# Retimed RMSNorm stages, deferred modulation work and a reordered start-up in a fused conditional transformer block

A Trainium2 kernel in Tile, reviewed for correctness before it was run.

## The reference

~~~python
import numpy as np
import jax
import jax.numpy as jnp
def _softmax(x, axis=-1):
    return jax.nn.softmax(x, axis=axis)
def _gelu(x):
    return jax.nn.gelu(x, approximate=True)
def _silu(x):
    return jax.nn.silu(x)
def _sigmoid(x):
    return jax.nn.sigmoid(x)
def _layernorm(x, axis=-1, eps=1e-05):
    m = jnp.mean(x, axis=axis, keepdims=True)
    v = jnp.var(x, axis=axis, keepdims=True)
    return (x - m) / jnp.sqrt(v + eps)
def _scatter_add(tgt, idx, src, axis=0):
    return tgt.at[idx].add(src)
def _segment_sum(src, seg, n):
    return jax.ops.segment_sum(src, seg, n)
kernel_name = 'mk_cond_resid_d1_seqx_r2_696c7f'
def setup_inputs(seed: int=0):
    np.random.seed(seed)
    _w = jnp.asarray
    def _rec_inputs():
        import jax
        import jax.numpy as jnp
        _rk = jax.random.key(seed)
        x = 7.22e-05 + 1 * jax.random.normal(jax.random.fold_in(_rk, 1), (4, 1024, 512), jnp.float32)
        _lenS = 1024 - jax.random.randint(jax.random.fold_in(_rk, 7), (4,), 0, max(1, 1024 // 4) + 1, jnp.int32)
        _lenS2 = 1024 - jax.random.randint(jax.random.fold_in(_rk, 8), (4,), 0, max(1, 1024 // 4) + 1, jnp.int32)
        cond_256 = 0.000887014 + 1.03683 * jax.random.normal(jax.random.fold_in(_rk, 11), (4, 128), jnp.float32)
        return (x, cond_256)
    x, cond_256 = _rec_inputs()
    def _L0_cond_setup():
        import jax, jax.numpy as jnp
        import numpy as np
        D_MODEL = 512
        D_T = 128
        N_HEADS = 16
        HIDDEN = 4 * D_MODEL
        EPS = 1e-06
        def _tc_rmsnorm(x, t, gw, gb, bw, bb):
            g = (t @ gw.T + gb)[:, None, :]
            b = (t @ bw.T + bb)[:, None, :]
            inv_rms = jax.lax.rsqrt(jnp.mean(x * x, axis=-1, keepdims=True) + EPS)
            return g * x * inv_rms + b
        def _attention(x, Wq, Wk, Wv, Wo):
            B, L, D = x.shape
            H = N_HEADS
            dh = D // H
            scale = np.sqrt(dh).astype(np.float32)
            q = (x @ Wq.T).reshape(B, L, H, dh)
            k = (x @ Wk.T).reshape(B, L, H, dh)
            v = (x @ Wv.T).reshape(B, L, H, dh)
            attn = jnp.einsum('blhd,bmhd->bhlm', q, k) / scale
            p = jax.nn.softmax(attn, axis=-1)
            o = jnp.einsum('bhlm,bmhd->blhd', p, v).reshape(B, L, D)
            return o @ Wo.T
        def _swiglu(x, gate_w, hid_w, out_w):
            return jax.nn.silu(x @ gate_w.T) * (x @ hid_w.T) @ out_w.T
        key = jax.random.key(seed)
        ks = jax.random.split(key, 20)
        B, L = (8, 512)
        s_d = 1.0 / np.sqrt(D_MODEL)
        s_t = 1.0 / np.sqrt(D_T)
        s_h = 1.0 / np.sqrt(HIDDEN)
        return {'x': jax.random.normal(ks[0], (B, L, D_MODEL), jnp.float32), 't': jax.random.normal(ks[1], (B, D_T), jnp.float32), 'Wq': jax.random.normal(ks[2], (D_MODEL, D_MODEL), jnp.float32) * s_d, 'Wk': jax.random.normal(ks[3], (D_MODEL, D_MODEL), jnp.float32) * s_d, 'Wv': jax.random.normal(ks[4], (D_MODEL, D_MODEL), jnp.float32) * s_d, 'Wo': jax.random.normal(ks[5], (D_MODEL, D_MODEL), jnp.float32) * s_d, 'g1w': jax.random.normal(ks[6], (D_MODEL, D_T), jnp.float32) * s_t, 'g1b': jnp.ones((D_MODEL,), jnp.float32), 'b1w': jax.random.normal(ks[7], (D_MODEL, D_T), jnp.float32) * s_t, 'b1b': jnp.zeros((D_MODEL,), jnp.float32), 'g2w': jax.random.normal(ks[8], (D_MODEL, D_T), jnp.float32) * s_t, 'g2b': jnp.ones((D_MODEL,), jnp.float32), 'b2w': jax.random.normal(ks[9], (D_MODEL, D_T), jnp.float32) * s_t, 'b2b': jnp.zeros((D_MODEL,), jnp.float32), 'gate_w': jax.random.normal(ks[10], (HIDDEN, D_MODEL), jnp.float32) * s_d, 'hid_w': jax.random.normal(ks[11], (HIDDEN, D_MODEL), jnp.float32) * s_d, 'out_w': jax.random.normal(ks[12], (D_MODEL, HIDDEN), jnp.float32) * s_h}
    _L0_cond_all = _L0_cond_setup()
    _L0_cond_in = {k: v for k, v in _L0_cond_all.items() if k in ('Wq', 'Wk', 'Wv', 'Wo', 'g1w', 'g1b', 'b1w', 'b1b', 'g2w', 'g2b', 'b2w', 'b2b', 'gate_w', 'hid_w', 'out_w')}
    del _L0_cond_all
    return {'x': x, 'cond_256': cond_256, 'L0_cond_Wq': _L0_cond_in['Wq'], 'L0_cond_Wk': _L0_cond_in['Wk'], 'L0_cond_Wv': _L0_cond_in['Wv'], 'L0_cond_Wo': _L0_cond_in['Wo'], 'L0_cond_g1w': _L0_cond_in['g1w'], 'L0_cond_g1b': _L0_cond_in['g1b'], 'L0_cond_b1w': _L0_cond_in['b1w'], 'L0_cond_b1b': _L0_cond_in['b1b'], 'L0_cond_g2w': _L0_cond_in['g2w'], 'L0_cond_g2b': _L0_cond_in['g2b'], 'L0_cond_b2w': _L0_cond_in['b2w'], 'L0_cond_b2b': _L0_cond_in['b2b'], 'L0_cond_gate_w': _L0_cond_in['gate_w'], 'L0_cond_hid_w': _L0_cond_in['hid_w'], 'L0_cond_out_w': _L0_cond_in['out_w']}
def reference(x, cond_256, L0_cond_Wq, L0_cond_Wk, L0_cond_Wv, L0_cond_Wo, L0_cond_g1w, L0_cond_g1b, L0_cond_b1w, L0_cond_b1b, L0_cond_g2w, L0_cond_g2b, L0_cond_b2w, L0_cond_b2b, L0_cond_gate_w, L0_cond_hid_w, L0_cond_out_w):
    import jax
    import jax.numpy as jnp
    def _L0_cond_ref(x, t, Wq, Wk, Wv, Wo, g1w, g1b, b1w, b1b, g2w, g2b, b2w, b2b, gate_w, hid_w, out_w):
        import jax, jax.numpy as jnp
        import numpy as np
        D_MODEL = 512
        D_T = 128
        N_HEADS = 16
        HIDDEN = 4 * D_MODEL
        EPS = 1e-06
        def _tc_rmsnorm(x, t, gw, gb, bw, bb):
            g = (t @ gw.T + gb)[:, None, :]
            b = (t @ bw.T + bb)[:, None, :]
            inv_rms = jax.lax.rsqrt(jnp.mean(x * x, axis=-1, keepdims=True) + EPS)
            return g * x * inv_rms + b
        def _attention(x, Wq, Wk, Wv, Wo):
            B, L, D = x.shape
            H = N_HEADS
            dh = D // H
            scale = np.sqrt(dh).astype(np.float32)
            q = (x @ Wq.T).reshape(B, L, H, dh)
            k = (x @ Wk.T).reshape(B, L, H, dh)
            v = (x @ Wv.T).reshape(B, L, H, dh)
            attn = jnp.einsum('blhd,bmhd->bhlm', q, k) / scale
            p = jax.nn.softmax(attn, axis=-1)
            o = jnp.einsum('bhlm,bmhd->blhd', p, v).reshape(B, L, D)
            return o @ Wo.T
        def _swiglu(x, gate_w, hid_w, out_w):
            return jax.nn.silu(x @ gate_w.T) * (x @ hid_w.T) @ out_w.T
        x = x + _attention(_tc_rmsnorm(x, t, g1w, g1b, b1w, b1b), Wq, Wk, Wv, Wo)
        return x + _swiglu(_tc_rmsnorm(x, t, g2w, g2b, b2w, b2b), gate_w, hid_w, out_w)
    x = x + _L0_cond_ref(x, cond_256, L0_cond_Wq, L0_cond_Wk, L0_cond_Wv, L0_cond_Wo, L0_cond_g1w, L0_cond_g1b, L0_cond_b1w, L0_cond_b1b, L0_cond_g2w, L0_cond_g2b, L0_cond_b2w, L0_cond_b2b, L0_cond_gate_w, L0_cond_hid_w, L0_cond_out_w)
    return x
_drawn_inputs = setup_inputs
def setup_inputs(seed=0):
    import zlib
    import numpy as np
    out = dict(_drawn_inputs(seed))
    spreads = {'L0_cond_g1b': (1.0, 0.2),
     'L0_cond_b1b': (0.0, 0.1),
     'L0_cond_g2b': (1.0, 0.2),
     'L0_cond_b2b': (0.0, 0.1)}
    factors = {}
    for name, (base, spread) in spreads.items():
        noise = np.random.default_rng([zlib.crc32(name.encode()), seed]).standard_normal(out[name].shape)
        drawn = base * np.exp(spread * noise) if base else spread * noise
        out[name] = jnp.asarray(drawn.astype(out[name].dtype))
    for name, factor in factors.items():
        out[name] = (out[name] * factor).astype(out[name].dtype)
    return out
~~~

## The kernel before

This version passed the check below.

~~~python
import math
from collections import deque
from contextlib import ExitStack
import concourse.bass as bass
import concourse.tile as tile
from concourse import mybir
from concourse.masks import make_identity
from concourse._compat import with_exitstack
F32 = mybir.dt.float32
BF16 = mybir.dt.bfloat16
AF = mybir.ActivationFunctionType
ALU = mybir.AluOpType
AX = mybir.AxisListType
PSUM = bass.MemoryType.PSUM
P = 128
NB = 512
EPS = 1e-6
N_HEADS = 16
@with_exitstack
def tile_cond_transformer_block(
    ctx: ExitStack,
    tc: tile.TileContext,
    x: bass.AP,
    cond_t: bass.AP,
    mod_w: bass.AP,
    mod_b: bass.AP,
    kq_w: bass.AP,
    vo_w: bass.AP,
    gh_w: bass.AP,
    out_w: bass.AP,
    out: bass.AP,
):
    nc = tc.nc
    NBLK, _, C, _ = x.shape
    B = cond_t.shape[1]
    D = C * P
    NF = gh_w.shape[0]
    QB = NBLK // B
    L = QB * NB
    KT = L // P
    DH = D // N_HEADS
    HG = P // DH
    FG = 4
    HQ = 256
    QT = HQ // P
    UN = KT // 2
    RAW = 9
    PACE = 1.64
    SCALE = 1.0 / math.sqrt(DH)
    const = ctx.enter_context(tc.tile_pool(name="const", bufs=1))
    sb = ctx.enter_context(tc.tile_pool(name="sb", bufs=1))
    ps_sc = ctx.enter_context(tc.tile_pool(name="ps_sc", bufs=1, space=PSUM))
    ps_av = ctx.enter_context(tc.tile_pool(name="ps_av", bufs=1, space=PSUM))
    ps = ctx.enter_context(tc.tile_pool(name="ps", bufs=3, space=PSUM))
    ident = const.tile([P, P], F32, tag="ident", name="ident")
    make_identity(nc, ident)
    ident_bf = const.tile([P, P], BF16, tag="ident_bf", name="ident_bf")
    make_identity(nc, ident_bf)
    ones_mean = const.tile([P, P], F32, tag="ones_mean", name="ones_mean")
    nc.vector.memset(ones_mean, 1.0 / D)
    ones_sum = const.tile([P, DH], F32, tag="ones_sum", name="ones_sum")
    nc.vector.memset(ones_sum, 1.0)
    eps = const.tile([P, 1], F32, tag="eps", name="eps")
    nc.vector.memset(eps, EPS)
    NP = 3 * HG
    split = [const.tile([P, QT, P], BF16, tag=f"split{i}", name=f"split{i}") for i in range(2)]
    for t in split:
        nc.vector.memset(t, 0.0)
    pick = const.tile([NP, HG], F32, tag="pick", name="pick")
    nc.vector.tensor_reduce(pick, ident[:NP, :NP].rearrange("p (h i) -> p h i", i=3), AX.X, ALU.add)
    select = const.tile([NP, HG, P], BF16, tag="select", name="select")
    nc.vector.tensor_copy(select, pick.unsqueeze(2).to_broadcast([NP, HG, P]))
    mod = const.tile([P, 4 * C, B], F32, tag="mod", name="mod")
    condT = const.tile([P, B], F32, tag="condT", name="condT")
    modb = const.tile([P, 4 * C], F32, tag="modb", name="modb")
    modw = sb.tile([P, 4 * D], F32, tag="b", name="modw", bufs=2)
    nc.scalar.dma_start(out=condT, in_=cond_t)
    nc.scalar.dma_start(out=modb, in_=mod_b)
    for i in range(2):
        nc.scalar.dma_start(out=modw[:, i * 2 * D : (i + 1) * 2 * D], in_=mod_w[:, i * 2 * D : (i + 1) * 2 * D])
    kq_s = {(b, hg): tc.dram_tile([P, 2, L], F32, name=f"kqs{b}_{hg}") for b in range(B) for hg in range(C)}
    v_s = [tc.dram_tile([P, C, KT, P], F32, name=f"vs{b}") for b in range(B)]
    columns = [P]
    def mm(dst, w, moving, start: bool, stop: bool):
        n = columns[0]
        for k in range(0, P, n):
            nc.tensor.matmul(dst[k : k + n, :], w[:, k : k + n], moving, start=start, stop=stop)
    y, wkq, wv, wo, kq, v = {}, {}, {}, {}, {}, {}
    raw, rmax, shift, mT, av, acc, avs, oT = {}, {}, {}, {}, {}, {}, {}, {}
    x2, res, h, fw, ow = {}, {}, {}, {}, {}
    state = {}
    def norm_squares(dst, tag: str):
        total = None
        for c in range(C):
            sq = sb.tile([P, NB], F32, tag="t", name=f"sq{tag}_{c}", bufs=3)
            nc.scalar.activation(sq, dst[:, c, :], AF.Square)
            if c == 0:
                total = sb.tile([P, NB], F32, tag="tot", name=f"tot{tag}", bufs=1)
                first = sq
            elif c == 1:
                nc.gpsimd.tensor_tensor(total, first, sq, ALU.add)
            else:
                nc.gpsimd.tensor_tensor(total, total, sq, ALU.add)
        state[tag] = total
    def norm_root(tag: str):
        pm = ps.tile([P, NB], F32, tag="w", name=f"pm{tag}")
        mm(pm, ones_mean, state.pop(tag), True, True)
        inv = sb.tile([P, NB], F32, tag="inv", name=f"inv{tag}", bufs=1)
        nc.scalar.activation(inv, pm, AF.Sqrt, bias=eps)
        state[tag] = inv
    def norm_scale(dst, tag: str):
        inv = state.pop(tag)
        nc.vector.reciprocal(inv, inv)
        for c in range(C):
            nc.gpsimd.tensor_tensor(dst[:, c, :], dst[:, c, :], inv, ALU.mult)
    def norm_mod(which: int, b: int, dst, c: int):
        nc.scalar.activation(
            dst[:, c, :],
            dst[:, c, :],
            AF.Identity,
            bias=mod[:, (2 * which + 1) * C + c, b : b + 1],
            scale=mod[:, 2 * which * C + c, b : b + 1],
        )
    def norm_sum(dst, tag: str):
        pm = ps.tile([P, NB], F32, tag="w", name=f"pm{tag}")
        for c in range(C):
            sq = sb.tile([P, NB], F32, tag="t", name=f"sq{tag}_{c}", bufs=3)
            nc.scalar.activation(sq, dst[:, c, :], AF.Square)
            nc.tensor.matmul(pm, ones_mean, sq, start=(c == 0), stop=(c == C - 1))
        inv = sb.tile([P, NB], F32, tag="inv" if tag == "a0_0" else "tot", name=f"inv{tag}", bufs=1)
        nc.scalar.activation(inv, pm, AF.Sqrt, bias=eps)
        nc.vector.reciprocal(inv, inv)
        state[tag] = inv
    def norm_rest(which: int, b: int, dst, tag: str):
        inv = state.pop(tag)
        for c in range(C):
            nc.vector.tensor_tensor(dst[:, c, :], dst[:, c, :], inv, ALU.mult)
            norm_mod(which, b, dst, c)
    def load_y(b: int, half: int):
        t = sb.tile([P, C, NB], F32, tag="a", name=f"y{b}_{half}", bufs=3)
        for c in range(0, C, 1 if b == 0 else C):
            to = slice(c, c + 1 if b == 0 else C)
            nc.sync.dma_start(out=t[:, to, :], in_=x[b * QB + half][:, to, :])
        y[b, half] = t
    def load_wkq(hg: int):
        t = sb.tile([P, 2, C, P], F32, tag="fw", name=f"wkq{hg}", bufs=3)
        nc.sync.dma_start(out=t, in_=kq_w[hg])
        wkq[hg] = t
    def project_kq(b: int, hg: int, which: int, half: int):
        pp = ps.tile([P, NB], F32, tag="w", name=f"pkq{b}_{hg}_{which}_{half}")
        for c in range(C):
            mm(pp, wkq[hg][:, which, c, :], y[b, half][:, c, :], c == 0, c == C - 1)
        def evict():
            if (b, hg) == (0, 0) and (which, half) != (1, 1):
                at = which * L + half * NB
                t = kq[0][:, at : at + NB]
            else:
                t = sb.tile([P, NB], F32, tag="st", name=f"st{b}_{hg}_{which}_{half}", bufs=2)
            nc.scalar.activation(t, pp, AF.Copy, scale=SCALE if which else 1.0)
            nc.sync.dma_start(out=kq_s[b, hg][:, which, half * NB : (half + 1) * NB], in_=t)
        return evict
    def project_v(b: int, kt: int):
        half, col = divmod(kt * P, NB)
        pp = ps.tile([P, NB], F32, tag="w", name=f"pv{b}_{kt}")
        for c in range(C):
            mm(pp, y[b, half][:, c, col : col + P], wv[0][:, c, :], c == 0, c == C - 1)
        def evict():
            t = sb.tile([P, NB], F32, tag="st", name=f"sv{b}_{kt}", bufs=2)
            nc.scalar.copy(t, pp)
            nc.sync.dma_start(out=v_s[b][:, :, kt, :], in_=t.rearrange("p (a c) -> p a c", a=C))
        return evict
    def load_kq(m: int):
        n, hg = divmod(m, C)
        b, qb = divmod(n, QB)
        t = sb.tile([P, L + NB], F32, tag="kq", name=f"kq{m}", bufs=2)
        nc.sync.dma_start(out=t[:, :L], in_=kq_s[b, hg][:, 0, :])
        nc.sync.dma_start(out=t[:, L:], in_=kq_s[b, hg][:, 1, qb * NB : (qb + 1) * NB])
        kq[m] = t
    def load_v(m: int):
        n, hg = divmod(m, C)
        t = sb.tile([P, KT, P], F32, tag="v", name=f"v{m}", bufs=2)
        nc.sync.dma_start(out=t, in_=v_s[n // QB][:, hg, :, :])
        v[m] = t
    def scores(r: int):
        j, u = divmod(r, UN)
        m, qh = divmod(j, NB // HQ)
        t = kq[m]
        sc = ps_sc.tile([P, HG, 2, HQ], F32, tag="sc", name=f"sc{r}")
        q0 = L + qh * HQ
        for k in range(2):
            kt = 2 * u + k
            for i in range(HG):
                rows = slice(i * DH, (i + 1) * DH)
                nc.tensor.matmul(
                    sc[:, i, k, :], t[rows, kt * P : (kt + 1) * P], t[rows, q0 : q0 + HQ], start=True, stop=True
                )
        raw[r] = sb.tile([P, HG, 2, HQ], F32, tag="raw", name=f"raw{r}", bufs=RAW)
        state["sc", r] = sc
    def keep(r: int):
        nc.scalar.copy(raw[r], state.pop(("sc", r)))
    def running_max(r: int):
        j, u = divmod(r, UN)
        if u == 0:
            return
        if u == 1:
            rmax[j] = sb.tile([P, HG, 2, HQ], F32, tag="rmax", name=f"rmax{j}")
            nc.vector.tensor_tensor(rmax[j], raw[r - 1], raw[r], ALU.max)
        else:
            nc.vector.tensor_tensor(rmax[j], rmax[j], raw[r], ALU.max)
    def fold_max(j: int):
        t = rmax[j]
        nc.vector.tensor_tensor(t[:, :, 0, :], t[:, :, 0, :], t[:, :, 1, :], ALU.max)
    def max_T(j: int):
        pt = ps_sc.tile([P, HQ // P, HG, P], F32, tag="sc", name=f"mt{j}")
        for qt in range(HQ // P):
            for i in range(HG):
                nc.tensor.transpose(pt[:, qt, i, :], rmax[j][:, i, 0, qt * P : (qt + 1) * P], ident)
        state["mt", j] = pt
    def parts(j: int):
        top = sb.tile([P, HQ // P, HG], F32, tag="top", name=f"top{j}")
        nc.vector.tensor_reduce(top, state.pop(("mt", j)), AX.X, ALU.max)
        to = split[j % 2][:, :, :NP].rearrange("p a (h i) -> p a h i", i=3)
        nc.vector.tensor_scalar_mul(to[:, :, :, 0], top, -1.0)
        nc.vector.tensor_tensor(top, top, to[:, :, :, 0], ALU.add)
        nc.vector.tensor_scalar_mul(to[:, :, :, 1], top, -1.0)
        nc.vector.scalar_tensor_tensor(to[:, :, :, 2], top, -1.0, to[:, :, :, 1], ALU.mult, ALU.subtract)
    def parts_T(j: int):
        pt = ps.tile([P, HQ // P, P], BF16, tag="w", name=f"pt{j}")
        for qt in range(HQ // P):
            nc.tensor.transpose(pt[:, qt, :], split[j % 2][:, qt, :], ident_bf)
        mT[j] = sb.tile([NP, HQ], BF16, tag="mT", name=f"mT{j}", bufs=2)
        nc.scalar.copy(mT[j], pt[:NP, :, :].rearrange("p a b -> p (a b)"))
    def spread(j: int):
        shift[j] = sb.tile([P, HG, HQ], F32, tag="shift", name=f"shift{j}")
        t = mT.pop(j)
        for k in range(0, HG, 2):
            pp = ps.tile([P, 2, HQ], F32, tag="w", name=f"sp{j}_{k}")
            for i in range(2):
                nc.tensor.matmul(pp[:, i, :], select[:, k + i, :], t, start=True, stop=True)
            nc.scalar.copy(shift[j][:, k : k + 2, :], pp)
    def shifted(r: int):
        t = raw[r]
        nc.vector.tensor_tensor(
            t, t, shift[r // UN].unsqueeze(2).to_broadcast([P, HG, 2, HQ]), ALU.add
        )
    def exponential(r: int):
        nc.scalar.activation(raw[r], raw[r], AF.Exp)
    def weighted(r: int):
        j, u = divmod(r, UN)
        m = j // (NB // HQ)
        if u == 0:
            av[j] = ps_av.tile([P, HQ], F32, tag="av", name=f"av{j}")
        for k in range(2):
            kt = 2 * u + k
            for i in range(HG):
                nc.tensor.matmul(
                    av[j][i * DH : (i + 1) * DH, :],
                    v[m][:, kt, i * DH : (i + 1) * DH],
                    raw[r][:, i, k, :],
                    start=(kt == 0),
                    stop=(kt == KT - 1),
                )
    def accumulate(r: int):
        j, u = divmod(r, UN)
        if u == 0:
            acc[j] = raw[r]
        else:
            nc.gpsimd.dma_start(
                out=acc[j].rearrange("p h k q -> p (h k q)"),
                in_=raw[r].rearrange("p h k q -> p (h k q)"),
                accum_op=ALU.add,
            )
    def fold_sum(j: int):
        t = acc[j]
        nc.vector.tensor_tensor(t[:, :, 0, :], t[:, :, 0, :], t[:, :, 1, :], ALU.add)
    def take_av(j: int):
        avs[j] = sb.tile([P, HQ], F32, tag="avs", name=f"avs{j}", bufs=2)
        nc.scalar.copy(avs[j], av.pop(j))
    def sums(j: int):
        total = ps.tile([P, HQ], F32, tag="w", name=f"sum{j}")
        a = acc.pop(j)
        for i in range(HG):
            nc.tensor.matmul(total[i * DH : (i + 1) * DH, :], ones_sum, a[:, i, 0, :], start=True, stop=True)
        state["sum", j] = total
    def normalize(j: int):
        m, qh = divmod(j, NB // HQ)
        n, hg = divmod(m, C)
        rec = sb.tile([P, HQ], F32, tag="rec", name=f"rec{j}", bufs=2)
        nc.vector.reciprocal(rec, state.pop(("sum", j)))
        if qh == 0:
            oT[n, hg] = sb.tile([P, NB], F32, tag=f"oT{hg}", name=f"oT{m}")
        nc.gpsimd.tensor_tensor(oT[n, hg][:, qh * HQ : (qh + 1) * HQ], avs.pop(j), rec, ALU.mult)
    def load_res(n: int):
        res[n] = sb.tile([P, C, NB], F32, tag="b", name=f"res{n}", bufs=2)
        nc.sync.dma_start(out=res[n], in_=x[n])
    def project_out(n: int, d: int):
        if d == 0:
            x2[n] = sb.tile([P, C, NB], F32, tag="a", name=f"x2_{n}", bufs=3)
        if d % 2 == 0:
            wo[0] = sb.tile([P, C, 2 * P], F32, tag="fw", name=f"wo{n}_{d}", bufs=3)
            nc.sync.dma_start(out=wo[0], in_=vo_w[1][:, :, d * P : (d + 2) * P])
        pp = ps.tile([P, NB], F32, tag="w", name=f"po{n}_{d}")
        for c in range(C):
            mm(pp, wo[0][:, c, d % 2 * P : (d % 2 + 1) * P], oT[n, c], c == 0, c == C - 1)
        def evict():
            nc.vector.tensor_tensor(x2[n][:, d, :], pp, res[n][:, d, :], ALU.add)
            nc.gpsimd.tensor_tensor(res[n][:, d, :], res[n][:, d, :], x2[n][:, d, :], ALU.add)
        return evict
    def load_f(n: int, f: int):
        t = sb.tile([P, 2, C, P], F32, tag="fw", name=f"fw{n}_{f}", bufs=3)
        nc.sync.dma_start(out=t, in_=gh_w[f])
        fw[n, f] = t
        t = sb.tile([P, D], F32, tag="ow", name=f"ow{n}_{f}", bufs=FG + 1)
        nc.sync.dma_start(out=t, in_=out_w[f])
        ow[n, f] = t
    def hidden(n: int, f: int, a: int):
        if a == 0:
            load_f(n, f)
        pp = ps.tile([P, NB], F32, tag="w", name=f"ph{n}_{f}_{a}")
        for c in range(C):
            mm(pp, fw[n, f][:, a, c, :], x2[n][:, c, :], c == 0, c == C - 1)
        def evict():
            if a == 0:
                t = sb.tile([P, NB], F32, tag="t", name=f"t{n}_{f}", bufs=3)
                nc.scalar.activation(t, pp, AF.Tanh, scale=0.5)
                h[n, f] = sb.tile([P, NB], F32, tag="h", name=f"h{n}_{f}", bufs=FG + 1)
                nc.vector.scalar_tensor_tensor(h[n, f], t, 1.0, pp, ALU.add, ALU.mult)
            else:
                nc.vector.tensor_tensor(h[n, f], pp, h[n, f], ALU.mult)
        return evict
    def contract(n: int, g: int, d: int):
        pp = ps.tile([P, NB], F32, tag="w", name=f"pc{n}_{g}_{d}")
        for k in range(FG):
            f = g * FG + k
            mm(pp, ow[n, f][:, d * P : (d + 1) * P], h[n, f], k == 0, k == FG - 1)
        def evict():
            r = res[n][:, d, :]
            nc.vector.scalar_tensor_tensor(r, pp, 0.5, r, ALU.mult, ALU.add)
            if g == NF // FG - 1:
                nc.sync.dma_start(out=out[n][:, d, :], in_=r)
        return evict
    NR = NBLK * C * (NB // HQ) * UN
    BS = C * (NB // HQ) * UN
    MS = BS // C
    pinned = {}
    first = deque()
    queue = deque()
    ended = {}
    def pin(g, fn, *a):
        pinned.setdefault(g, []).append((fn, a))
    def after(g, fn, *a):
        ended.setdefault(g, []).append((fn, a))
    def chains_of(b: int, half: int):
        todo = []
        for hg in range(C):
            todo.append((load_wkq, project_kq, (b, hg, 0, half)))
            todo.append((None, project_kq, (b, hg, 1, half)))
        for kt in range(half * KT // 2, (half + 1) * KT // 2):
            todo.append((None, project_v, (b, kt)))
        return todo
    def enqueue(g: int, load, fn, a):
        queue.append((g, load, fn, a))
    for kt in range(KT // 2, KT):
        enqueue(0, None, project_v, (0, kt))
    for hg in range(1, C):
        enqueue(0, load_wkq, project_kq, (0, hg, 0, 0))
        enqueue(0, None, project_kq, (0, hg, 0, 1))
        enqueue(0, None, project_kq, (0, hg, 1, 0))
    for hg in range(C):
        enqueue(0, load_wkq, project_kq, (0, hg, 1, 1))
    for b in range(1, B):
        for half in range(QB):
            s = (len(queue) + 1) // 2
            if s > BS + 8:
                s += 2
            tag = f"a{b}_{half}"
            pin(s - 8, load_y, b, half)
            after(s - 6, lambda b=b, half=half, tag=tag: norm_squares(y[b, half], tag))
            after(s - 5, norm_root, tag)
            after(s - 4, lambda b=b, half=half, tag=tag: norm_scale(y[b, half], tag))
            for c in range(C):
                after(s - 2 + c // 2, lambda b=b, half=half, c=c: norm_mod(0, b, y[b, half], c))
            for load, fn, a in chains_of(b, half):
                enqueue(s, load, fn, a)
    for n in range(NBLK):
        g0 = (n + 1) * BS
        pin(g0 - 2, load_res, n)
        for d in range(C):
            first.append((g0 + 8, None, project_out, (n, d)))
        if n < NBLK - 1:
            tag = f"f{n}"
            after(g0 + 10, lambda n=n, tag=tag: norm_squares(x2[n], tag))
            after(g0 + 11, norm_root, tag)
            after(g0 + 12, lambda n=n, tag=tag: norm_scale(x2[n], tag))
            for c in range(C):
                after(g0 + 13 + c // 2, lambda n=n, c=c: norm_mod(1, n // QB, x2[n], c))
            g1 = g0 + 15
        else:
            g1 = 1 << 20
        for g in range(NF // FG):
            for k in range(FG):
                for a in range(2):
                    enqueue(g1, None, hidden, (n, g * FG + k, a))
            for d in range(C):
                enqueue(g1, None, contract, (n, g, d))
    for m in range(1, NBLK * C):
        pin(m * MS - 2, load_kq, m)
    for m in range(NBLK * C):
        pin(m * MS + 4, load_v, m)
    def chain(g: int):
        q = first if first and first[0][0] <= g else queue
        if not q or q[0][0] > g:
            return None
        _, load, fn, a = q.popleft()
        if load is not None:
            load(a[1])
        return fn(*a)
    with tc.manual_schedule(
        engines={mybir.EngineType.PE, mybir.EngineType.DVE, mybir.EngineType.Activation, mybir.EngineType.Pool}
    ):
        load_y(0, 0)
        load_wkq(0)
        load_y(0, 1)
        wv[0] = sb.tile([P, C, D], F32, tag="b", name="wv", bufs=2)
        nc.sync.dma_start(out=wv[0], in_=vo_w[0])
        norm_sum(y[0, 0], "a0_0")
        pm = ps.tile([P, 4 * C, B], F32, tag="w", name="pmod")
        for k in range(2):
            cols = slice(k * 2 * C, (k + 1) * 2 * C)
            for i in range(k * 2 * C, (k + 1) * 2 * C):
                nc.tensor.matmul(pm[:, i, :], modw[:, i * P : (i + 1) * P], condT, start=True, stop=True)
            nc.vector.tensor_tensor(
                mod[:, cols, :], pm[:, cols, :], modb[:, cols].unsqueeze(2).to_broadcast([P, 2 * C, B]), ALU.add
            )
            if k == 0:
                norm_rest(0, 0, y[0, 0], "a0_0")
                norm_sum(y[0, 1], "a0_1")
        kq[0] = sb.tile([P, L + NB], F32, tag="kq", name="kq0", bufs=2)
        project_kq(0, 0, 0, 0)()
        project_kq(0, 0, 1, 0)()
        norm_rest(0, 0, y[0, 1], "a0_1")
        for kt in range(KT // 2):
            project_v(0, kt)()
        project_kq(0, 0, 0, 1)()
        late = None
        credit = 0.0
        g = 0
        while g < NR + 10 or pinned or ended:
            kind = g % UN
            r_x, r_v = g - UN - 1, g - UN - 2
            x_on, v_on = 0 <= r_x < NR, 0 <= r_v < NR
            j_m = g // UN - 1
            m_on = 0 <= j_m < NR // UN
            j_s = g // UN - 2
            s_on = 0 <= j_s < NR // UN
            j_n = g // UN - 3
            n_on = 0 <= j_n < NR // UN
            columns[0] = DH
            if g < NR:
                scores(g)
            if kind == 0 and n_on:
                normalize(j_n)
            if kind == 3 and s_on:
                fold_sum(j_s)
            if x_on and kind != 1:
                shifted(r_x)
            if late is not None:
                late()
                late = None
            for fn, a in pinned.pop(g, []):
                fn(*a)
            if kind == 1 and m_on:
                spread(j_m)
            if g < NR:
                keep(g)
            if kind == 1 and x_on:
                shifted(r_x)
            if x_on:
                exponential(r_x)
            if v_on:
                weighted(r_v)
                accumulate(r_v)
            if kind == 1 and s_on:
                take_av(j_s)
            if kind == 0 and m_on:
                fold_max(j_m)
            credit = min(credit + (2.0 if g < BS + 15 else PACE), 2.9)
            due = bool(first) and first[0][0] <= g
            evict = None
            if credit >= 1 or due or kind == 0:
                evict = chain(g)
                credit -= evict is not None
            if kind == 3 and s_on:
                sums(j_s)
            if g < NR:
                running_max(g)
            if evict is not None:
                evict()
            if kind == 0 and m_on:
                columns[0] = P
                max_T(j_m)
                parts(j_m)
            if credit >= 1 or due or kind == 0:
                late = chain(g)
                credit -= late is not None
            if kind == 0 and m_on:
                parts_T(j_m)
            columns[0] = DH
            for fn, a in ended.pop(g, []):
                fn(*a)
            g += 1
        columns[0] = P
        if late is not None:
            late()
        n = NBLK - 1
        held = [q for q in queue if q[3][0] < n]
        queue = deque(q for q in queue if q[3][0] == n)
        squares = []
        for c, tag in enumerate(("st", "st", "tot", "inv")):
            sq = sb.tile([P, NB], F32, tag=tag, name=f"sqf{n}_{c}", bufs=2 if tag == "st" else 1)
            nc.scalar.activation(sq, x2[n][:, c, :], AF.Square)
            squares.append(sq)
        for _, _, fn, a in held[:2]:
            fn(*a)()
        pm = ps.tile([P, NB], F32, tag="w", name=f"pmf{n}")
        for c in range(C):
            nc.tensor.matmul(pm, ones_mean, squares[c], start=(c == 0), stop=(c == C - 1))
        inv = sb.tile([P, NB], F32, tag="tot", name=f"invf{n}", bufs=1)
        nc.scalar.activation(inv, pm, AF.Sqrt, bias=eps)
        nc.vector.reciprocal(inv, inv)
        state[f"f{n}"] = inv
        for _, _, fn, a in held[2:]:
            fn(*a)()
        norm_rest(1, n // QB, x2[n], f"f{n}")
        while first or queue:
            chain(1 << 30)()
def kernel(**inputs):
    import numpy as np
    import concourse.bacc as bacc
    from concourse.bass_utils import run_bass_kernel_spmd
    given = {k.removeprefix("L0_cond_"): np.asarray(a) for k, a in inputs.items()}
    x = given["x"]
    B, L, D = x.shape
    C = D // P
    NF = given["gate_w"].shape[0] // P
    NBLK = B * L // NB
    norms = ("g1", "b1", "g2", "b2")
    def inputs_first(w):
        return w.reshape(-1, P, C, P).transpose(0, 3, 2, 1)
    arrays = {
        "x": x.reshape(NBLK, NB, C, P).transpose(0, 3, 2, 1),
        "cond_t": given["cond_256"].T,
        "mod_w": np.concatenate([given[f"{n}w"].T for n in norms], axis=1),
        "mod_b": np.concatenate([given[f"{n}b"].reshape(C, P) for n in norms], axis=0).T,
        "kq_w": np.stack([inputs_first(given["Wk"]), inputs_first(given["Wq"])], axis=2),
        "vo_w": np.stack([given[w].reshape(D, C, P).transpose(2, 1, 0) for w in ("Wv", "Wo")]),
        "gh_w": np.stack([inputs_first(given["gate_w"]), inputs_first(given["hid_w"])], axis=2),
        "out_w": given["out_w"].reshape(D, NF, P).transpose(1, 2, 0),
    }
    arrays = {f"in_{k}": np.ascontiguousarray(a) for k, a in arrays.items()}
    nc = bacc.Bacc("TRN2", target_bir_lowering=False, num_devices=1)
    args = [
        nc.dram_tensor(k, a.shape, mybir.dt.from_np(a.dtype), kind="ExternalInput").ap() for k, a in arrays.items()
    ]
    args.append(nc.dram_tensor("out", arrays["in_x"].shape, F32, kind="ExternalOutput").ap())
    with tile.TileContext(nc) as tc:
        tile_cond_transformer_block(tc, *args)
    got = run_bass_kernel_spmd(nc, [arrays], core_ids=[0]).results[0]["out"]
    return got.transpose(0, 3, 2, 1).reshape(B, L, D)
~~~

## The change

The change shortens the kernel's start by loading the first half of the modulation weights early on the sync queue and deferring the second half's matmuls and add, `modulation(1)`, until after the first value projection. It keeps the tensor engine fed by issuing both first key/query projections before the second block's norm, and evicting them after it. Inside the main loop, each norm is split into finer stages (squares, root, reciprocal, scale, modulate). The root moves to a new halfway slot, the scaling moves from GpSimd to the vector engine, and PACE is retuned to match.

~~~diff
--- before.py
+++ after.py
@@ -44,9 +44,9 @@
     HQ = 256
     QT = HQ // P
     UN = KT // 2
     RAW = 9
-    PACE = 1.64
+    PACE = 1.6
     SCALE = 1.0 / math.sqrt(DH)
     const = ctx.enter_context(tc.tile_pool(name="const", bufs=1))
     sb = ctx.enter_context(tc.tile_pool(name="sb", bufs=1))
     ps_sc = ctx.enter_context(tc.tile_pool(name="ps_sc", bufs=1, space=PSUM))
@@ -75,10 +75,8 @@
     modb = const.tile([P, 4 * C], F32, tag="modb", name="modb")
     modw = sb.tile([P, 4 * D], F32, tag="b", name="modw", bufs=2)
     nc.scalar.dma_start(out=condT, in_=cond_t)
     nc.scalar.dma_start(out=modb, in_=mod_b)
-    for i in range(2):
-        nc.scalar.dma_start(out=modw[:, i * 2 * D : (i + 1) * 2 * D], in_=mod_w[:, i * 2 * D : (i + 1) * 2 * D])
     kq_s = {(b, hg): tc.dram_tile([P, 2, L], F32, name=f"kqs{b}_{hg}") for b in range(B) for hg in range(C)}
     v_s = [tc.dram_tile([P, C, KT, P], F32, name=f"vs{b}") for b in range(B)]
     columns = [P]
     def mm(dst, w, moving, start: bool, stop: bool):
@@ -107,13 +105,14 @@
         mm(pm, ones_mean, state.pop(tag), True, True)
         inv = sb.tile([P, NB], F32, tag="inv", name=f"inv{tag}", bufs=1)
         nc.scalar.activation(inv, pm, AF.Sqrt, bias=eps)
         state[tag] = inv
+    def norm_inverse(tag: str):
+        nc.vector.reciprocal(state[tag], state[tag])
     def norm_scale(dst, tag: str):
         inv = state.pop(tag)
-        nc.vector.reciprocal(inv, inv)
-        for c in range(C):
-            nc.gpsimd.tensor_tensor(dst[:, c, :], dst[:, c, :], inv, ALU.mult)
+        for c in range(C):
+            nc.vector.tensor_tensor(dst[:, c, :], dst[:, c, :], inv, ALU.mult)
     def norm_mod(which: int, b: int, dst, c: int):
         nc.scalar.activation(
             dst[:, c, :],
             dst[:, c, :],
@@ -135,8 +134,11 @@
         inv = state.pop(tag)
         for c in range(C):
             nc.vector.tensor_tensor(dst[:, c, :], dst[:, c, :], inv, ALU.mult)
             norm_mod(which, b, dst, c)
+    def load_modw(which: int):
+        cols = slice(which * 2 * D, (which + 1) * 2 * D)
+        nc.sync.dma_start(out=modw[:, cols], in_=mod_w[:, cols])
     def load_y(b: int, half: int):
         t = sb.tile([P, C, NB], F32, tag="a", name=f"y{b}_{half}", bufs=3)
         for c in range(0, C, 1 if b == 0 else C):
             to = slice(c, c + 1 if b == 0 else C)
@@ -344,11 +346,14 @@
     MS = BS // C
     pinned = {}
     first = deque()
     queue = deque()
+    halfway = {}
     ended = {}
     def pin(g, fn, *a):
         pinned.setdefault(g, []).append((fn, a))
+    def between(g, fn, *a):
+        halfway.setdefault(g, []).append((fn, a))
     def after(g, fn, *a):
         ended.setdefault(g, []).append((fn, a))
     def chains_of(b: int, half: int):
         todo = []
@@ -373,12 +378,13 @@
             s = (len(queue) + 1) // 2
             if s > BS + 8:
                 s += 2
             tag = f"a{b}_{half}"
-            pin(s - 8, load_y, b, half)
-            after(s - 6, lambda b=b, half=half, tag=tag: norm_squares(y[b, half], tag))
-            after(s - 5, norm_root, tag)
-            after(s - 4, lambda b=b, half=half, tag=tag: norm_scale(y[b, half], tag))
+            pin(s - 9, load_y, b, half)
+            after(s - 7, lambda b=b, half=half, tag=tag: norm_squares(y[b, half], tag))
+            between(s - 5, norm_root, tag)
+            after(s - 4, norm_inverse, tag)
+            after(s - 3, lambda b=b, half=half, tag=tag: norm_scale(y[b, half], tag))
             for c in range(C):
                 after(s - 2 + c // 2, lambda b=b, half=half, c=c: norm_mod(0, b, y[b, half], c))
             for load, fn, a in chains_of(b, half):
                 enqueue(s, load, fn, a)
@@ -389,13 +395,14 @@
             first.append((g0 + 8, None, project_out, (n, d)))
         if n < NBLK - 1:
             tag = f"f{n}"
             after(g0 + 10, lambda n=n, tag=tag: norm_squares(x2[n], tag))
-            after(g0 + 11, norm_root, tag)
-            after(g0 + 12, lambda n=n, tag=tag: norm_scale(x2[n], tag))
+            between(g0 + 12, norm_root, tag)
+            after(g0 + 13, norm_inverse, tag)
+            after(g0 + 14, lambda n=n, tag=tag: norm_scale(x2[n], tag))
             for c in range(C):
-                after(g0 + 13 + c // 2, lambda n=n, c=c: norm_mod(1, n // QB, x2[n], c))
-            g1 = g0 + 15
+                after(g0 + 15 + c // 2, lambda n=n, c=c: norm_mod(1, n // QB, x2[n], c))
+            g1 = g0 + 17
         else:
             g1 = 1 << 20
         for g in range(NF // FG):
             for k in range(FG):
@@ -418,30 +425,35 @@
     with tc.manual_schedule(
         engines={mybir.EngineType.PE, mybir.EngineType.DVE, mybir.EngineType.Activation, mybir.EngineType.Pool}
     ):
         load_y(0, 0)
+        load_modw(0)
         load_wkq(0)
         load_y(0, 1)
         wv[0] = sb.tile([P, C, D], F32, tag="b", name="wv", bufs=2)
         nc.sync.dma_start(out=wv[0], in_=vo_w[0])
+        load_modw(1)
         norm_sum(y[0, 0], "a0_0")
         pm = ps.tile([P, 4 * C, B], F32, tag="w", name="pmod")
-        for k in range(2):
+        def modulation(k: int):
             cols = slice(k * 2 * C, (k + 1) * 2 * C)
             for i in range(k * 2 * C, (k + 1) * 2 * C):
                 nc.tensor.matmul(pm[:, i, :], modw[:, i * P : (i + 1) * P], condT, start=True, stop=True)
             nc.vector.tensor_tensor(
                 mod[:, cols, :], pm[:, cols, :], modb[:, cols].unsqueeze(2).to_broadcast([P, 2 * C, B]), ALU.add
             )
-            if k == 0:
-                norm_rest(0, 0, y[0, 0], "a0_0")
-                norm_sum(y[0, 1], "a0_1")
+        modulation(0)
+        norm_rest(0, 0, y[0, 0], "a0_0")
         kq[0] = sb.tile([P, L + NB], F32, tag="kq", name="kq0", bufs=2)
-        project_kq(0, 0, 0, 0)()
-        project_kq(0, 0, 1, 0)()
+        evicts = [project_kq(0, 0, which, 0) for which in range(2)]
+        norm_sum(y[0, 1], "a0_1")
+        for evict in evicts:
+            evict()
         norm_rest(0, 0, y[0, 1], "a0_1")
         for kt in range(KT // 2):
             project_v(0, kt)()
+            if kt == 0:
+                modulation(1)
         project_kq(0, 0, 0, 1)()
         late = None
         credit = 0.0
         g = 0
@@ -483,9 +495,9 @@
             if kind == 1 and s_on:
                 take_av(j_s)
             if kind == 0 and m_on:
                 fold_max(j_m)
-            credit = min(credit + (2.0 if g < BS + 15 else PACE), 2.9)
+            credit = min(credit + (2.0 if g < BS + 17 else PACE), 2.9)
             due = bool(first) and first[0][0] <= g
             evict = None
             if credit >= 1 or due or kind == 0:
                 evict = chain(g)
@@ -495,8 +507,10 @@
             if g < NR:
                 running_max(g)
             if evict is not None:
                 evict()
+            for fn, a in halfway.pop(g, []):
+                fn(*a)
             if kind == 0 and m_on:
                 columns[0] = P
                 max_T(j_m)
                 parts(j_m)
~~~

## The check

The check is the build for the chip, then a run in the instruction-level simulator with its race detector on. The run must end, and the outputs must be finite and agree with the reference within bounds. The ways it can end:

A. it passes
B. a data race: two accesses to the same memory (SBUF, PSUM or DRAM) that nothing orders, a PSUM bank conflict among them
C. a semaphore race: a wait that different increments can meet, or an increment or clear that is not ordered with a wait and can change what the wait sees
D. deadlock or hang: instructions wait on each other for ever, whether the build finds the cycle, the simulator stops, or the run times out
E. NaN or inf turns up in an output or on the way
F. wrong values: finite, but they differ from the reference by more than the check allows
G. a read of memory that was never written or still holds another tile's data, or an access out of bounds
H. the build refuses the kernel: no space, an operand or instruction that the hardware rules do not allow, or a check of the builder such as low-precision accumulation
I. the chip stops the program with an error

## The review, before the run

**Least trusted place: PSUM slots in the start-up.** Pool `ps` has `bufs=3`, and every tile in it uses tag "w", so it has three one-bank slots. The other five banks belong to `ps_sc` (four) and `ps_av` (one). The block runs under `tc.manual_schedule` for PE, DVE, Activation and Pool, so each of those engines issues in the order written.

Slot trace, in PE order:
1. `norm_sum(y[0, 0], "a0_0")`: `pma0_0` takes slot 0. It is freed by its Sqrt on ScalarE.
2. `modulation(0)`: `pmod` takes slot 1. `modulation(1)` writes and reads the same tile, and now runs only after `project_v(0, 0)`. The slot stays held until then.
3. `evicts = [project_kq(0, 0, which, 0) for which in range(2)]`: `pkq0_0_0_0` takes slot 2 and `pkq0_0_1_0` takes slot 0 after the first Sqrt. Their only readers are the Copy activations inside `evict`, which have not been issued yet.
4. `norm_sum(y[0, 1], "a0_1")`: `pma0_1` is a fourth live tile.

A slot for `pma0_1` can come from three places:
- `pmod` needs the later matmuls of `modulation(1)`, which sit behind `pma0_1` on PE.
- Each `pkq` needs its Copy on ScalarE. Those follow `norm_sum`'s four Squares and its Sqrt in ScalarE order.
- That Sqrt reads `pma0_1`.

So PE waits for a Copy, the Copy waits behind the Sqrt, and the Sqrt waits for PE.

ScalarE sticks even sooner. The `sq` tiles use tag "t" with `bufs=3`, so the fourth Square needs the first `sq` released. Its reader is the first matmul into `pma0_1`, which cannot start.

The old order evicted each projection at once (`project_kq(0, 0, 0, 0)()`) and ran the a0_1 norm before either projection, so three slots sufficed. Only free reordering on ScalarE could rescue the new order, and the manual schedule excludes that.

**Main-loop PSUM.** In a kind-3 trip, `sums` holds one slot and `late` takes one; the halfway `norm_root` takes one only in kind-0 and kind-2 trips. The root's Sqrt is issued immediately. `normalize` and `late()` free the others at the top of the next trip. Safe.

**Norm stages.** Order is squares at s-7, root halfway through s-5, reciprocal at the end of s-4, scale at s-3 and modulation at s-2 and s-1. The x2 norm keeps the same order and `g1 = g0 + 17`. Single-buffered "tot" and "inv" are reused at least six trips apart. Safe.

**Earliest loads.** The start queue has 17 entries, so the first s is 9 and `pin(s - 9, ...)` lands on trip 0. `y1_1` loads at trip 6, and the last use of `y0_0` is queue entry 12, also at about trip 6. Safe.

**modw.** Two column halves are loaded separately and each is read only by its own `modulation` call. Tag "b" has two slots, for `modw` and `wv`; `res0` comes at trip 30. Norm 1 reads `mod` only for `which=0`, which are columns 0 to 7 from `modulation(0)`. Safe.

**PACE 1.6.** This gives about 51 credits per 32 trips against 52 chains. The backlog is a few chains, far below what would trap `res` or `x2`, and the tail drains `held`. Safe.

**Halfway dictionary.** It is missing from the loop condition, but its last key is 224+12=236, below NR+10=266. Safe.

**Numerics and races.** Scaling on VectorE does the same fp32 product. Tile derives the semaphores, so no new unordered access appears.

Chances: A 8%, B 1%, C 1%, D 86%, E 0.5%, F 1%, G 1%, H 1%, I 0.5%.

Forecast: D

## The result

The version deadlocked.

~~~text
DeadlockException: Deadlock detected!
Tile sqa0_1_3_195 (needed by I-196, InstActivation from kernel.py::127) is waiting for a slot of tag 't' of pool 'sb' (bufs=3); all of that tag's slots are held by sqa0_1_0_186, sqa0_1_1_189, sqa0_1_2_192.
Tile wkq3_578 (needed by I-579, InstDMACopy from kernel.py::149) is waiting for a slot of tag 'fw' of pool 'sb' (bufs=3); all of that tag's slots are held by wkq0_130, wkq1_378, wkq2_465.
Tile y1_1_634 (needed by I-635, InstDMACopy from kernel.py::145) is waiting for a slot of tag 'a' of pool 'sb' (bufs=3); all of that tag's slots are held by y0_0_124, y0_1_132, y1_0_271.
Tile res0_2481 (needed by I-2482, InstDMACopy from kernel.py::297) is waiting for a slot of tag 'b' of pool 'sb' (bufs=2); all of that tag's slots are held by modw_97, wv_137.
Tile ow0_5_4402 (needed by I-4403, InstDMACopy from kernel.py::316) is waiting for a slot of tag 'ow' of pool 'sb' (bufs=5); all of that tag's slots are held by ow0_0_3867, ow0_1_3934, ow0_2_4001, ow0_3_4079, ow0_4_4318.
Tile pma0_1_185 (needed by I-188, InstMatmult from kernel.py::128) is waiting for a slot of tag 'w' of pool 'ps' (bufs=3); all of that tag's slots are held by pkq0_0_0_0_175, pkq0_0_1_0_180, pmod_156.
If the tiles on a line above must be live at the same time, raise bufs= for their tag or give some of them another tag.
  line 580, in kernel: with tile.TileContext(nc) as tc:
~~~

## The repair

A later version passed the same check. Against the failing version:

~~~diff
--- before.py
+++ after.py
@@ -433,8 +433,8 @@
         nc.sync.dma_start(out=wv[0], in_=vo_w[0])
         load_modw(1)
         norm_sum(y[0, 0], "a0_0")
-        pm = ps.tile([P, 4 * C, B], F32, tag="w", name="pmod")
         def modulation(k: int):
+            pm = ps.tile([P, 4 * C, B], F32, tag="w", name=f"pmod{k}")
             cols = slice(k * 2 * C, (k + 1) * 2 * C)
             for i in range(k * 2 * C, (k + 1) * 2 * C):
                 nc.tensor.matmul(pm[:, i, :], modw[:, i * P : (i + 1) * P], condT, start=True, stop=True)
~~~

## Why

**The fault.** The failing version keeps three PSUM tiles of pool `ps`, tag "w", alive across the point where a fourth is first written. The pool has `bufs=3`.

Code order at start-up:

- `modulation(0)` first writes `pmod`. The tile is allocated once, outside the function, by `pm = ps.tile([P, 4 * C, B], F32, tag="w", name="pmod")`. Its last accesses are in `modulation(1)`, after `project_v(0, 0)`.
- `evicts = [project_kq(0, 0, which, 0) for which in range(2)]` first writes `pkq0_0_0_0` and `pkq0_0_1_0`. Their only readers are the Copy activations run by `evict()`, after the next `norm_sum`.
- `norm_sum(y[0, 1], "a0_1")` first writes `pma0_1`.

So the waiter `pma0_1` comes after the first write of all three holders and before the last access of all three. The earlier `pma0_0` is already released by its Sqrt, and that slot is reused.

`tc.manual_schedule` fixes the order on PE and Activation, so neither engine can go around:

- On PE, the matmuls of `modulation(1)` that `pmod` still awaits stand behind the matmuls into `pma0_1`; the VectorE add that reads them stands behind the reciprocal of `norm_sum`.
- On ScalarE, the two evicting Copies stand behind the four Squares and the Sqrt of `norm_sum`. That Sqrt reads `pma0_1`.

**The tool's message.** The last tile line is the root: `pma0_1_185` waits, and `pkq0_0_0_0_175`, `pkq0_0_1_0_180` and `pmod_156` hold.

The first tile line is the same knot on ScalarE. The fourth Square needs a "t" slot, and the first three squares are read by the matmuls into `pma0_1`. A fourth "t" slot would only move the stop to the Sqrt.

The "fw", "a", "b" and "ow" lines are later loads. By the code, their holders' last readers come behind the stuck matmul on PE.

**Why the earlier version passed.** It ran both halves of `pmod` and the a0_1 sum before either projection, and it evicted each projection at once.

**The repair.** The allocation moves into `modulation`, as `name=f"pmod{k}"`. The last access of `pmod0` is now the VectorE add inside `modulation(0)`, which depends only on earlier work. Its slot is released in time for `pma0_1`. The live set at that point is the two `pkq` tiles and `pma0_1`, which makes three.

`pmod1` is first written, in code order, after the Copies of both projections, the Sqrt of the norm and the copy of the first value projection. Each call writes and reads only its own columns, so the split leaves no unwritten read. This removes the cycle rather than hiding it.

The two changed lines, the deleted allocation and the new one, are the whole repair. The new name string does nothing to the cycle beyond keeping the names distinct.

**Other fixes.** The message suggests raising `bufs=`. That does not fit here: `ps_sc` takes four banks, `ps_av` one and `ps` three, which is all eight. Evicting the projections before `norm_sum(y[0, 1], "a0_1")` should also break the cycle (not run).

**Not settled.** No run shows which new lines pay off in time.

## On a chip

Nothing reaches the chip, because the deadlock is found when the kernel is built. Were the same order and slot waits emitted, PE and ScalarE would wait on each other for ever; the code shows the cycle, and the Trainium skill's page "Debugging Trainium Hangs" names an unsatisfiable set of dependencies or semaphore waits as a cause of a kernel hang.

## The review in hindsight

The review was right, and the deciding step was the slot trace in PE order. It called `pma0_1` "a fourth live tile" and then checked, for each of the three holders, where the accesses it still awaits stand in engine order. The tool named the same three holders, and the review also foresaw the fourth Square waiting on tag "t".

One sentence is too narrow: "Only free reordering on ScalarE could rescue the new order". Moving the matmuls of `modulation(1)` ahead of `pma0_1` on PE, together with its add ahead of the reciprocal of `norm_sum` on VectorE, would have released `pmod` as well. The review's own list names the PE half of that route, and the repair frees the same holder by splitting the tile. The forecast did not depend on it, since PE and VectorE are in the manual schedule too.

## What to carry to other kernels

When a change postpones an eviction or the second half of a split computation, recount the live tiles of each tag at every first write between the old place and the new one. A tile allocated once and used by two separated calls holds its slot through everything between them; allocate it per call if the calls share no data. Under a fixed engine order, check for each holder whether its last access, or anything that access waits for, stands behind the waiter on the same engine or behind work that depends on the waiter. Where PSUM's eight banks are all taken, shortening a lifetime is open when raising `bufs` is not.
